# A change to a kernel

A Trainium2 kernel in raw Bass. Each change is traced through the code before it is run; then its result is given, and at the end why.

## The inputs

From the reference program:

~~~python
kernel_name = 'mk_adaln_d1_jaxref_r8_8e0eb6'
~~~

The reference program's inputs, by name, type and shape:

~~~text
L0_attn_x: float32 [8, 512, 128]
L0_attn_Wq: float32 [128, 128]
L0_attn_bq: float32 [128]
L0_attn_Wk: float32 [128, 128]
L0_attn_bk: float32 [128]
L0_attn_Wv: float32 [128, 128]
L0_attn_bv: float32 [128]
L0_attn_Wo: float32 [128, 128]
L0_attn_bo: float32 [128]
L0_attn_Wpk: float32 [128, 128]
L0_attn_bpk: float32 [128]
L0_attn_Wpq: float32 [128, 128]
L0_attn_bpq: float32 [128]
L0_attn_rel_emb: float32 [128, 128]
L0_ffn_gate_w: float32 [8, 128]
L0_ffn_expert_gate: float32 [8, 352, 128]
L0_ffn_expert_up: float32 [8, 352, 128]
L0_ffn_expert_down: float32 [8, 128, 352]
L0_ffn_shared_gate: float32 [352, 128]
L0_ffn_shared_up: float32 [352, 128]
L0_ffn_shared_down: float32 [128, 352]
L0_c: float32 [8, 128]
L0_wmod: float32 [128, 768]
~~~

## The kernel

This version passes the check below. Parts that the changes do not touch are left out, as marked.

~~~python
import numpy as np
import concourse.bass as bass
from concourse import mybir
from contextlib import ExitStack
F32 = mybir.dt.float32
BF16 = mybir.dt.bfloat16
ALU = mybir.AluOpType
ACT = mybir.ActivationFunctionType
AX = mybir.AxisListType
B, T, C = 8, 512, 128
H, D = 16, 8
P = 128
NB = T // P
R = P // D
NA = P // R
SPAN = 64
E, F = 8, 352
NE = E + 1
FC = [(0, 128), (128, 128), (256, 96)]
NF = len(FC)
SCALE = float(1.0 / np.sqrt(np.float32(D * 3)))
EPS = 1e-5
EW = 256
WIN = 256
SLOTS = 4
QUAD = 4
CHUNKS = NB * H // QUAD
C2P_SLOTS = 4
HG = 4
SEL = P // NB
VW = H * (D + 1) + SEL - D - 1
PARTS = (0, 0), (0, 1), (1, 0), (1, 1), (0, 2), (2, 0)
QK_ROWS = len(PARTS) * D
CONST = 64
ROWS = CONST + 9
TAB_V = (-48, -112)
TAB_W = 176
CHAIN = 96
FIRST_HEAD = 4
CHAIN_PREP = 1
def adaln_layer(nc, x, wq, wk, wv, wo, wpk, wpq, rel, rel_rev, cols, bv, gate_w, w_gate, w_up,
# ... lines 42 to 44 left out
    with ctx:
        def sb(name, shape, dt=F32):
            return ctx.enter_context(nc.sbuf_tensor(name, shape, dt))
        def sem(name):
            return ctx.enter_context(nc.semaphore(name))
        parts_dram = nc.dram_tensor("parts", [3, P, 2, T], BF16, kind="Internal").ap()
        ends_dram = nc.dram_tensor("end_parts", [3, 2 * H, 2, T], BF16, kind="Internal").ap()
        pk_dram = nc.dram_tensor("pk_parts", [3, P, P], BF16, kind="Internal").ap()
        skew_dram = nc.dram_tensor("c2p_windows", [H * NB * P * WIN + P], F32, kind="Internal")
        rows_dram = nc.dram_tensor("position_rows", [P, 2, EW], F32, kind="Internal")
# ... lines 55 to 68 left out
        eps_sb = sb("eps_sb", [P, 1])
        one_sb = sb("one_sb", [P, 1])
        fixed_sb = sb("fixed_sb", [ROWS, 3])
        spread_in = sb("spread_in", [QK_ROWS, P])
        spread_sb = sb("spread_sb", [QK_ROWS, P], BF16)
# ... lines 74 to 88 left out
        e_part = [p[0:2 * H, :, :] for p in part]
        q_rows = sb("q_rows", [ROWS, H, T], BF16)
        k_rows = [sb(f"k_rows{side}", [ROWS, H, T], BF16) for side in range(2)]
        gather_sb = sb("gather_sb", [P, SEL])
        win = sb("win", [P, SLOTS, NB, WIN])
# ... lines 94 to 121 left out
        ps = ctx.enter_context(nc.psum_tensor("ps", [P, 8, T], F32))
        ORDER = 0, 1, 2, 3
        def bank_of(h, n):
            return (h % 2) * NB if n == ORDER[0] else ORDER.index(n)
        PT0, XB, VB = 5, 7, 4
        RAW_BANK = XB, VB
        MEAN1, VAR1 = 1, 2
        loads, tabs, parts_out = sem("loads"), sem("tabs"), sem("parts_out")
        pk_out, pk_stacked, q_stacked = sem("pk_out"), sem("pk_stacked"), sem("q_stacked")
        fixed_loaded, rows_set = sem("fixed_loaded"), sem("rows_set")
        consts = sem("consts")
        setup_pe, setup_dve, setup_act = sem("setup_pe"), sem("setup_dve"), sem("setup_act")
        rows_out = sem("rows_out")
        chain, chain_prep, chain_setup, split_chain = (sem(n) for n in ("chain", "chain_prep", "chain_setup", "split_chain"))
# ... lines 136 to 139 left out
        qk_done, v_done, eq_done, ek_done = (sem(n) for n in ("qk_done", "v_done", "eq_done", "ek_done"))
# ... lines 141 to 154 left out
        LOADS = 20
        N_STACK = 2 * len(PARTS) + 12
        RAW_EXPERT = 4
        def raw_chunk(e, slot):
            return (e - RAW_EXPERT) * (NF + 1) + slot
        RAW_END = RAW_EXPERT + CHUNKS // (NF + 1)
        assert RAW_END <= NE
        def batches(eng, body):
            with eng.Fori(0, B - 1) as b:
                body(b, False)
            body(B - 1, True)
        block = ctx.enter_context(nc.Block())
        @block.sync
        def _(sp):
            sp.dma_start(fixed_sb[:, :], fixed).then_inc(fixed_loaded, 16)
            for dst, src in ((rel_sb[:, 0, :], rel), (rel_sb[:, 1, :], rel_rev), (cols_sb[:, :], cols),
                             (w_in[:, 3, :], wpk), (w_in[:, 4, :], wpq), (c_sb[:, :], c),
# ... lines 172 to 194 left out
            sp.wait_ge(pk_out, 16)
            for j, (iq, ik) in enumerate(PARTS):
                sp.dma_start(pk_rows[D * j:D * j + D, :, :],
                             pk_dram[ik].rearrange("(h d) s -> d h s", d=D)).then_inc(pk_stacked, 16)
            def load_window(h):
                sp.dma_start(win[:, h % SLOTS, :, :], bass.AP(skew_dram, h * NB * P * WIN, [[WIN, P], [P * WIN, NB], [1, WIN]])).then_inc(win_in[h % SLOTS], 16)
            def prepare(n):
# ... lines 202 to 214 left out
                sp.wait_ge(s_ps, n_heads)
                for j, (iq, ik) in enumerate(PARTS):
                    sp.dma_start(q_rows[D * j:D * j + D, :, :],
                                 parts_dram[iq, :, 0, :].rearrange("(h d) t -> d h t", d=D)).then_inc(q_stacked, 16)
                for j, (iq, ik) in enumerate(PARTS):
                    for rows in k_rows:
                        sp.dma_start(rows[D * j:D * j + D, :, :],
                                     parts_dram[ik, :, 1, :].rearrange("(h d) t -> d h t", d=D)).then_inc(stacked, 16)
                sp.wait_ge(e_parts, n1)
                for i in range(3):
                    sp.dma_start(ends_dram[i], e_part[i]).then_inc(parts_out, 16)
                for c in range(CHUNKS):
# ... lines 227 to 235 left out
                    if c < 3:
                        for side in range(2):
                            hs = slice(side * H, side * H + H)
                            for rows, r, col in ((q_rows, CONST + 3 * side + c, 0), (k_rows[side], CONST + 6 + c, 1)):
                                sp.dma_start(rows[r:r + 1, :, :],
                                             ends_dram[c, hs, col, :].rearrange("(o h) t -> o h t", o=1)).then_inc(stacked, 16)
                    if c == C2P_SLOTS + 1:
# ... lines 243 to 246 left out
                for k in range(C2P_SLOTS):
                    sp.wait_ge(c2p_out[k], c2p_waits[1])
            sp.wait_ge(rows_set, 3)
            prepare(0)
            for dst, src in ((wg_sb[:, :, :], w_gate), (wu_sb[:, :, :], w_up),
# ... lines 252 to 274 left out
        def _(pe):
            def mm(o, l, r_, start=True, stop=True):
                return pe.matmul(o, l, r_, start=start, stop=stop)
# ... lines 278 to 285 left out
            def expand_k(hn, bank):
                mm(ps[:, bank, :], spread_sb[:, :], k_rows[0][0:QK_ROWS, hn, :]).then_inc(xk_ps, 1)
            def prep_mean(n):
                pe.wait_ge(x_loaded, n * 16 + 16)
                mm(ps[:, MEAN1, :], ones_c[:, :], x_in[:, :]).then_inc(mean1, 1)
            def prep_var(n):
                pe.wait_ge(sq1s, n + 1)
                mm(ps[:, VAR1, :], ones_c[:, :], rstd1).then_inc(var1, 1)
            def prep_qk(n):
                pe.wait_ge(h1s, n + 1)
                mm(ps[:, XB, :], w_in[:, 0, :], hT[:, :]).then_inc(q_ps, 1)
                mm(ps[:, VB, :], w_in[:, 1, :], hT[:, :]).then_inc(k_ps, 1)
            def prep_v_ends(n):
                pe.wait_ge(qk_done, n + 1)
                for t in range(NB):
                    last = mm(ps[:, XB, t * P:(t + 1) * P], hT[:, t * P:(t + 1) * P], w_in[:, 2, :])
                last.then_inc(v_ps, 1)
                mm(ps[0:2 * H, VB, :], ends[:, 0, :], qk[:, 0, :]).then_inc(eq_ps, 1)
            def prep_ends_k(n):
                pe.wait_ge(v_done, n + 1)
                mm(ps[0:2 * H, XB, :], ends[:, 1, :], qk[:, 1, :]).then_inc(ek_ps, 1)
            def prep_raw(n, c):
                g, i = divmod(c, NB)
                if c == 0:
                    pe.wait_ge(q_stacked, n * (16 * len(PARTS)) + 16 * len(PARTS))
                    pe.wait_ge(ek_done, n + 1)
                elif c == 1:
                    pe.wait_ge(eq_done, n + 1)
                else:
                    pe.wait_ge(c2p_done, n * CHUNKS + c - 1)
                for j in range(QUAD):
                    h = g * QUAD + j
                    last = mm(ps[:, RAW_BANK[c % 2], j * P:(j + 1) * P], q_rows[0:QK_ROWS, h, i * P:(i + 1) * P],
                              pk_rows[:, h, :])
                last.then_inc(raw_ps, 1)
            def start_heads(n):
                pe.wait_ge(stacked, n * (16 * N_STACK) + 16 * N_STACK)
                pe.wait_ge(c2p_done, n * CHUNKS + CHUNKS)
                expand_k(0, XB)
            pe.wait_ge(setup_dve, 5)
            for stage in (prep_mean, prep_var, prep_qk, prep_v_ends, prep_ends_k):
                stage(0)
            pe.wait_ge(pk_stacked, 16 * len(PARTS))
            for c in range(CHUNKS):
                prep_raw(0, c)
            def scores_base(h, n, i, start, stop, keys=(0, P), side=None):
                j = (i + n) % NB
                side = side if side is not None else int(j > i)
                o = ps[:, bank_of(h, n), i * P + keys[0]:i * P + keys[1]]
                return mm(o, q_rows[:, h, i * P:(i + 1) * P], k_rows[side][:, h, j * P + keys[0]:j * P + keys[1]], start, stop)
            def scores_first(b, h):
                part = ps[:, bank_of(h, 0), :].rearrange("p (i k) -> p i k", i=NB)
                for i in range(NB):
                    scores_base(h, 0, i, i == 0, False, (0, SPAN), 0)
                    scores_base(h, 0, i, False, False, (SPAN, P), 1)
                pe.wait_ge(xk_done, b * H + h + 1)
                kx = k_exps[h % 2][:, :].rearrange("p (n k) -> p n k", n=NB)
                for q0 in (0, P // 2):
                    for a in range(NA):
                        side = int(a >= NA // 2)
                        v = q0 - R * a - TAB_V[side]
                        last = mm(part[q0:q0 + P // 2, :, R * a:R * a + R], tab[side][:, h, v:v + P // 2],
                                  kx[:, :, R * a:R * a + R], False, a == NA - 1)
                last.then_inc(s_ps, 1)
            def scores_rest(b, h):
                if h > 0:
                    pe.wait_ge(exp_done, b * (H * NB) + h * NB)
                kx = k_exps[h % 2][:, :].rearrange("p (n k) -> p n k", n=NB)
                for n in ORDER[1:]:
                    part = ps[:, bank_of(h, n), :].rearrange("p (i k) -> p i k", i=NB)
                    wrap = 0 if n == 3 else NB - 1
                    order = [i for i in range(NB) if i != wrap]
                    for i in order:
                        scores_base(h, n, i, i == order[0], False)
                    if n == 1:
                        for a in range(NA // 2):
                            ks, v = slice(R * a, R * a + R), SPAN - R * a - P - TAB_V[1]
                            mm(part[SPAN:P, 0:NB - 1, ks], tab[1][:, h, v:v + SPAN], kx[:, 1:NB, ks], False, False)
                    if n == 3:
                        for a in range(NA // 2, NA):
                            ks, v = slice(R * a, R * a + R), P - R * a - TAB_V[0]
                            mm(part[0:SPAN, 1:NB, ks], tab[0][:, h, v:v + SPAN], kx[:, 0:NB - 1, ks], False, False)
                    scores_base(h, n, wrap, False, True).then_inc(s_ps, 1)
            def transpose_probs(b, h, i):
                pe.wait_ge(exp_done, b * (H * NB) + h * NB + i + 1)
                if i >= 2:
                    pe.wait_ge(t_dve, b * (2 * H) + 2 * h + i - 1)
                elif h > 0:
                    pe.wait_ge(t_act, b * (2 * H) + 2 * (h - 1) + i + 1)
                for n in range(NB):
                    j = (i + n) % NB
                    last = pe.transpose(ps[:, PT0 + i % 2, j * P:(j + 1) * P], probs[:, h % 2, i, bank_of(h, n) - h % 2, :], id_sb[:, :])
                last.then_inc(t_ps, 1)
            def times_v(b, h):
                if h + 3 < H:
                    pe.wait_ge(xk_done, b * H + h + 4)
                elif h > 0:
                    pe.wait_ge(pv_copied, b * H + h)
                pe.wait_ge(t_dve, b * (2 * H) + 2 * h + 2)
                pe.wait_ge(t_act, b * (2 * H) + 2 * h + 2)
                for j in range(NB):
                    last = mm(ps[SEL * j:SEL * (j + 1), XB, :], v_sb[:, j, (D + 1) * h:(D + 1) * h + SEL], pT_sb[:, j, :])
                last.then_inc(pv_ps, 1)
            def sum_blocks(b, g):
                pe.wait_ge(pv_copied, b * H + (g + 1) * HG)
                for h in range(HG):
                    last = mm(ps[SEL * h:SEL * (h + 1), VB, :], gather_sb[:, :], pv_part[h][:, :])
                last.then_inc(sum_ps, 1)
            def transpose_context(b, g):
                pe.wait_ge(rows_copied, b * (H // HG) + g + 1)
                for i in range(NB):
                    last = pe.transpose(ps[:, VB, i * P:(i + 1) * P], ctx_rows[:, g % 2, i * P:(i + 1) * P], id_sb[:, :])
                last.then_inc(cq_ps, 1)
            def first_head(n):
                scores_first(n, 0)
                scores_rest(n, 0)
                pe.wait_ge(xk_done, n * H + 1)
                expand_k(1, XB)
            def second_head(n):
                scores_first(n, 1)
                pe.wait_ge(xk_done, n * H + 2)
                expand_k(2, XB)
            start_heads(0)
            pe.wait_ge(tabs, 16 * 2 * H)
            first_head(0)
            second_head(0)
            def body(b, last_batch):
                for h in range(1, H + 2):
                    if h < H:
                        scores_rest(b, h)
                    if h > HG and h % HG == 2 and h < H:
                        sum_blocks(b, h // HG - 1)
                    if h >= 2:
                        times_v(b, h - 2)
                    if h > HG and h % HG == 2:
                        transpose_context(b, h // HG - 1)
                    if h <= H:
                        transpose_probs(b, h - 1, 0)
                        transpose_probs(b, h - 1, 1)
                    if h < H - 1:
                        if h > HG and h % HG == 2:
                            pe.wait_ge(ctx_done, b * (H // HG) + h // HG)
                        scores_first(b, h + 1)
                    if h < H - 2:
                        if h >= 2:
                            pe.wait_ge(pv_copied, b * H + h - 1)
                        else:
                            pe.wait_ge(xk_done, b * H + h + 2)
                        expand_k(h + 2, XB)
                    if h <= H:
                        transpose_probs(b, h - 1, 2)
                        transpose_probs(b, h - 1, 3)
                    if not last_batch and h == H:
                        prep_mean(b + 1)
                if not last_batch:
                    prep_var(b + 1)
                sum_blocks(b, H // HG - 1)
                transpose_context(b, H // HG - 1)
                pe.wait_ge(ctx_done, (b + 1) * (H // HG))
                for i in range(NB):
                    last = pe.transpose(ps[:, PT0, i * P:(i + 1) * P], ctx_sb[:, i, :], id_sb[:, :])
                last.then_inc(ct_ps, 1)
                pe.wait_ge(ct_done, b + 1)
                mm(ps[:, PT0 + 1, :], w_in[:, 5, :], ctxT[:, :]).then_inc(wo_ps, 1)
                pe.wait_ge(x1_done, b + 1)
                mm(ps[:, PT0, :], ones_c[:, :], x1[:, :]).then_inc(mean2, 1)
                pe.wait_ge(sq2s, b + 1)
                mm(ps[:, PT0 + 1, :], ones_c[:, :], rstd2[:, :]).then_inc(var2, 1)
                pe.wait_ge(h2s, b + 1)
                for t in range(NB):
                    last = mm(ps[:, PT0, t * E:(t + 1) * E], h2[:, t * P:(t + 1) * P], gw_sb[:, :])
                last.then_inc(lg_ps, 1)
                preps = [] if last_batch else [prep_v_ends, prep_ends_k]
                def up(e):
                    for f, (f0, fn) in enumerate(FC):
                        u = e * NF + f
                        if u >= 2:
                            pe.wait_ge(hid_done, b * (NE * NF) + u - 1)
                        if not last_batch and RAW_EXPERT <= e < RAW_END:
                            prep_raw(b + 1, raw_chunk(e, f))
                        mm(ps[0:fn, u % 2, :], wg_sb[:, e, f0:f0 + fn], h2[:, :])
                        mm(ps[0:fn, 2 + u % 2, :], wu_sb[:, e, f0:f0 + fn], h2[:, :]).then_inc(gu_ps, 1)
                def down(e):
                    pe.wait_ge(hid_done, b * (NE * NF) + (e + 1) * NF)
                    if e >= 2:
                        pe.wait_ge(acc_done, b * NE + e - 1)
                    if e == 0:
                        pe.wait_ge(gate_in, b + 1)
                    for t in range(NB):
                        for f, (f0, fn) in enumerate(FC):
                            last = mm(ps[:, PT0 + e % 2, t * C:(t + 1) * C], hid[0:fn, (e % 2) * NF + f, t * P:(t + 1) * P],
                                      wd_sb[0:fn, e, f, :], f == 0, f == NF - 1)
                    last.then_inc(dn_ps, 1)
                pe.wait_ge(ffn_loads, 16 * 5)
                up(0)
                if not last_batch:
                    prep_qk(b + 1)
                for e in range(NE):
                    if not last_batch and e == NE - 2:
                        start_heads(b + 1)
                    if not last_batch and e == NE - 1:
                        pe.wait_ge(hid_done, (b + 1) * (NE * NF))
                        first_head(b + 1)
                    if e + 1 < NE:
                        up(e + 1)
                        if not last_batch and RAW_EXPERT <= e + 1 < RAW_END:
                            prep_raw(b + 1, raw_chunk(e + 1, NF))
                    down(e)
                    if e < len(preps):
                        preps[e](b + 1)
                if not last_batch:
                    second_head(b + 1)
                pe.wait_ge(acc_done, (b + 1) * NE)
                for t in range(NB):
                    last = pe.transpose(ps[:, PT0 + 1, t * P:(t + 1) * P], acc[:, t, :], id_sb[:, :])
                last.then_inc(at_ps, 1)
                pe.wait_ge(y_done, b + 1)
            batches(pe, body)
        @block.scalar
        def _(act):
            act.wait_ge(loads, 16 * LOADS)
            act.activation(mod_in[:, :], c_sb[:, :], ACT.Silu).then_inc(setup_act, 1)
            act.wait_ge(consts, 1)
            def square(n, cent, sq, xc, rstd):
                act.wait_ge(cent, n + 1)
                act.activation(rstd, xc, ACT.Square).then_inc(sq, 1)
            def log_var(n, var, done, rstd, bank):
                act.wait_ge(var, n + 1)
                act.activation(rstd, ps[:, bank, :], ACT.Ln, bias=eps_sb[:, 0:1]).then_inc(done, 1)
            def exp_half(n, done, rstd):
                act.wait_ge(done, n * 2 + 1)
                act.activation(rstd, rstd, ACT.Exp, scale=-0.5).then_inc(done, 1)
            square(0, cent1, sq1s, xc1, rstd1)
            log_var(0, var1, rstd1s, rstd1, VAR1)
            exp_half(0, rstd1s, rstd1)
            def copy_probs(b, h, i):
                act.wait_ge(t_ps, b * (H * NB) + h * NB + i + 1)
                act.activation(pT_sb[:, :, i * P:(i + 1) * P], ps[:, PT0 + i % 2, :].rearrange("p (n q) -> p n q", n=NB),
                               ACT.Copy).then_inc(t_act, 1)
            def copy_rows(b, g):
                act.wait_ge(sum_ps, b * (H // HG) + g + 1)
                act.activation(ctx_rows[:, g % 2, :], ps[:, VB, :], ACT.Copy).then_inc(rows_copied, 1)
            def exps(b, h):
                act.wait_ge(max_done, b * H + h + 1)
                for i in range(NB):
                    act.activation(probs[:, h % 2, i, :, :], ps[:, h % 2:h % 2 + NB, i * P:(i + 1) * P], ACT.Exp,
                                   bias=neg_max[:, h % 2, i:i + 1]).then_inc(exp_done, 1)
            exps(0, 0)
            def body(b, last_batch):
                for h in range(H + 2):
                    if h > HG and h % HG == 2:
                        copy_rows(b, h // HG - 1)
                    if h >= 2:
                        if (h - 2) % HG >= 2:
                            act.wait_ge(res_loaded, b * 16 + 16)
                        act.wait_ge(pv_ps, b * H + h - 1)
                        act.activation(pv_part[(h - 2) % HG][:, :], ps[:, XB, :], ACT.Copy).then_inc(pv_copied, 1)
                    if 0 < h < H:
                        exps(b, h)
                    if 1 <= h <= H:
                        copy_probs(b, h - 1, 2)
                        copy_probs(b, h - 1, 3)
                    if not last_batch and h == H:
                        square(b + 1, cent1, sq1s, xc1, rstd1)
                copy_rows(b, H // HG - 1)
                if not last_batch:
                    log_var(b + 1, var1, rstd1s, rstd1, VAR1)
                square(b, cent2, sq2s, xc2[:, :], rstd2[:, :])
                log_var(b, var2, rstd2s, rstd2[:, :], PT0 + 1)
                exp_half(b, rstd2s, rstd2[:, :])
                if not last_batch:
                    exp_half(b + 1, rstd1s, rstd1)
                act.wait_ge(gate_in, b + 1)
                act.activation(gp[:, :, :], gl[:, :, :], ACT.Exp).then_inc(gate_exp, 1)
                def silu(e):
                    for f, (f0, fn) in enumerate(FC):
                        u = e * NF + f
                        act.wait_ge(gu_ps, b * (NE * NF) + u + 1)
                        if u >= 2:
                            act.wait_ge(hid_done, b * (NE * NF) + u - 1)
                        act.activation(sg[0:fn, u % 2, :], ps[0:fn, u % 2, :], ACT.Silu).then_inc(silu_done, 1)
                silu(0)
                for e in range(NE):
                    if e + 1 < NE:
                        silu(e + 1)
                if not last_batch:
                    act.wait_ge(dn_ps, (b + 1) * NE)
                    exps(b + 1, 0)
            batches(act, body)
        @block.gpsimd
        def _(pool):
            pool.memset(one_sb[:, :], 1.0)
            pool.wait_ge(fixed_loaded, 16)
            for i in range(2):
                pool.tensor_copy(k_rows[i][:, :, :], fixed_sb[:, 1 + i:2 + i].unsqueeze(2).to_broadcast([ROWS, H, T])).then_inc(rows_set, 1)
            one_b = one_sb[:, :].unsqueeze(2).to_broadcast([P, 2, T])
            def split(parts, src, rest, n, before, done_sem):
                for i in range(3):
                    value = src if i == 0 else rest
                    ins = pool.tensor_tensor(parts[i], value, one_b[0:value.shape[0]], ALU.mult)
                    if i == 2:
                        ins.then_inc(done_sem, 1)
                        pool.wait_ge(done_sem, n + 1)
                        return
                    ins.then_inc(split_chain, 1)
                    pool.wait_ge(split_chain, n * 8 + before + 2 * i + 1)
                    pool.tensor_tensor(rest, value, parts[i], ALU.subtract).then_inc(split_chain, 1)
                    pool.wait_ge(split_chain, n * 8 + before + 2 * i + 2)
            def split_batch(n):
                pool.wait_ge(h1s, n + 1)
                pool.wait_ge(qk_done, n + 1)
                if not isinstance(n, int):
                    pool.wait_ge(parts_out, n * 96)
                split([p[:, :, :] for p in part], qk[:, :, :], norm1[:, :, :], n, 0, qk_parts)
                pool.wait_ge(eq_done, n + 1)
                pool.wait_ge(ek_done, n + 1)
                pool.wait_ge(parts_out, n * 96 + 48)
                split(e_part, ends_qk, ends_qk, n, 4, e_parts)
            pool.wait_ge(rows_set, 3)
            split_batch(0)
            with pool.Fori(1, B) as n:
                split_batch(n)
        @block.vector
        def _(dve):
            dve.wait_ge(fixed_loaded, 16)
            dve.tensor_copy(q_rows[:, :, :], fixed_sb[:, 0:1].unsqueeze(2).to_broadcast([ROWS, H, T])).then_inc(rows_set, 1)
            dve.memset(ones_c[:, :], 1.0 / C)
            dve.memset(v_sb[:, :, :], 1.0)
            dve.memset(win[:, :, :, :], 0.0).then_inc(win_zero, 1)
            dve.memset(eps_sb[:, :], EPS).then_inc(consts, 1)
            dve.wait_ge(loads, 16 * LOADS)
            dve.tensor_copy(spread_sb[:, :], spread_in[:, :]).then_inc(consts, 1)
            done = [0]
            def link_setup(ins):
                done[0] += 1
                ins.then_inc(chain_setup, 1)
                dve.wait_ge(chain_setup, done[0])
            dve.wait_ge(setup_pe, 1)
            link_setup(dve.tensor_copy(mods[:, :, :].rearrange("p b i -> p i b"),
                                 ps[:, 0, 0:6 * B].rearrange("p (i b) -> p i b", i=6)))
            for i in (1, 4):
                link_setup(dve.tensor_scalar(mods[:, :, i], mods[:, :, i], 1.0, None, ALU.add))
            for i in (2, 5):
                g = mods[:, :, i]
                link_setup(dve.tensor_scalar(mod_t[:, :, 0], g, 0.0, 2.0, ALU.is_ge, ALU.mult))
                link_setup(dve.tensor_scalar(mod_t[:, :, 0], mod_t[:, :, 0], 1.0, None, ALU.subtract))
                link_setup(dve.scalar_tensor_tensor(mod_t[:, :, 1], g, -1.0, g, ALU.mult, ALU.max))
                link_setup(dve.tensor_scalar(mod_t[:, :, 1], mod_t[:, :, 1], 0.25, None, ALU.max))
                link_setup(dve.tensor_tensor(g, mod_t[:, :, 0], mod_t[:, :, 1], ALU.mult))
            link_setup(dve.tensor_copy(mod_next[:, :], mods[:, 0, :]))
            dve.wait_ge(setup_pe, 3)
            for k, col in enumerate((2, 3)):
                link_setup(dve.tensor_scalar(pos[:, k, :], ps[:, 1 + k, 0:P], cols_sb[:, col:col + 1], None, ALU.add))
            end = [[pos[:, 0, 0:1], pos[:, 0, P - 1:P]], [pos[:, 1, P - 1:P], pos[:, 1, 0:1]]]
            for k, scale in enumerate((1.0, SCALE)):
                for side in range(2):
                    dve.tensor_scalar(ends[:, k, side * H:(side + 1) * H], own_sb[:, :], end[k][side], scale,
                                      ALU.mult, ALU.mult)
            lead = EW // 2 - SPAN + 1
            for side in range(2):
                row = ext[:, side, :]
                link_setup(dve.tensor_scalar(row[:, lead:lead + P], pos[:, 1, :], end[1][side], None, ALU.subtract))
                dve.tensor_copy(row[:, 0:lead], row[:, lead:lead + 1].to_broadcast([P, lead])).then_inc(setup_dve, 1)
                dve.tensor_copy(row[:, lead + P:EW], row[:, lead + P - 1:lead + P].to_broadcast([P, EW - lead - P])).then_inc(setup_dve, 1)
            link_setup(dve.tensor_copy(mod_t[:, 0, 0:1], end[0][1]))
            link_setup(dve.tensor_scalar(pos[:, 0, :], pos[:, 0, :], mod_t[:, 0, 0:1], None, ALU.subtract))
            rest = xc2[:, 0:P]
            for i in range(3):
                value = pos[:, 0, :] if i == 0 else rest
                if i < 2:
                    link_setup(dve.tensor_copy(pk_part[:, i, :], value))
                    link_setup(dve.tensor_tensor(rest, value, pk_part[:, i, :], ALU.subtract))
                else:
                    dve.tensor_copy(pk_part[:, i, :], value).then_inc(setup_dve, 1)
            pchain = [0]
            def step(ins, n):
                pchain[0] += 1
                ins.then_inc(chain_prep, 1)
                dve.wait_ge(chain_prep, n * CHAIN_PREP + pchain[0])
            def prep_centre(n):
                pchain[0] = 0
                dve.wait_ge(mean1, n + 1)
                dve.tensor_tensor(xc1, x_in[:, :], ps[:, MEAN1, :], ALU.subtract).then_inc(cent1, 1)
            def prep_norm(n):
                dve.wait_ge(rstd1s, n * 2 + 2)
                step(dve.tensor_tensor(xc1, xc1, rstd1, ALU.mult), n)
                dve.tensor_scalar(hT[:, :], xc1, mod_next[:, 1:2], mod_next[:, 0:1], ALU.mult, ALU.add).then_inc(h1s, 1)
            def prep_qk(n):
                dve.wait_ge(q_ps, n + 1)
                dve.tensor_scalar(qk[:, 0, :], ps[:, XB, :], cols_sb[:, 0:1], SCALE, ALU.add, ALU.mult)
                dve.wait_ge(k_ps, n + 1)
                dve.tensor_scalar(qk[:, 1, :], ps[:, VB, :], cols_sb[:, 1:2], None, ALU.add).then_inc(qk_done, 1)
            def prep_v_ends(n):
                dve.wait_ge(v_ps, n + 1)
                dve.tensor_tensor(v_heads[:, :, :, 0:D],
                                  ps[:, XB, :].rearrange("p (n h d) -> p n h d", n=NB, h=H),
                                  bv_sb[:, :].rearrange("p (h d) -> p h d", h=H).unsqueeze(1).to_broadcast([P, NB, H, D]),
                                  ALU.add).then_inc(v_done, 1)
                dve.wait_ge(eq_ps, n + 1)
                dve.tensor_copy(ends_qk[:, 0, :], ps[0:2 * H, VB, :]).then_inc(eq_done, 1)
            def prep_ends_k(n):
                dve.wait_ge(ek_ps, n + 1)
                dve.tensor_copy(ends_qk[:, 1, :], ps[0:2 * H, XB, :]).then_inc(ek_done, 1)
            place_b = place_sb[:, :].unsqueeze(1).to_broadcast([P, T // R, R])
            def expand_k(n, h, bank):
                dve.wait_ge(xk_ps, n * H + h + 1)
                dve.tensor_tensor(k_exps[h % 2][:, :].rearrange("p (a r) -> p a r", r=R),
                                  ps[:, bank, :].rearrange("p (a r) -> p a r", r=R), place_b, ALU.mult).then_inc(xk_done, 1)
            def make_c2p(n, c):
                dve.wait_ge(raw_ps, n * CHUNKS + c + 1)
                if not isinstance(n, int) or c >= C2P_SLOTS:
                    dve.wait_ge(c2p_out[c % C2P_SLOTS], n * (16 * CHUNKS // C2P_SLOTS) + (c // C2P_SLOTS) * 16)
                for j in range(QUAD):
                    row = ps[:, RAW_BANK[c % 2], j * P:(j + 1) * P]
                    last = dve.scalar_tensor_tensor(c2p[:, c % C2P_SLOTS, j, :], mask_sb[:, :], row[:, 0:1], row,
                                                    ALU.mult, ALU.add)
                last.then_inc(c2p_done, 1)
            prep_centre(0)
            prep_norm(0)
            prep_qk(0)
            prep_v_ends(0)
            prep_ends_k(0)
            assert pchain[0] == CHAIN_PREP, pchain
            for c in range(CHUNKS):
                make_c2p(0, c)
            expand_k(0, 0, XB)
            at = [0, 0]
            def signal(ins):
                at[1] += 1
                ins.then_inc(chain, 1)
                return at[1]
            def wait_for(number):
                dve.wait_ge(chain, at[0] * CHAIN + number)
            def link(ins):
                wait_for(signal(ins))
            def max_of(b, h, n):
                dve.wait_ge(s_ps, b * (H * NB) + h * NB + ORDER.index(n) + 1)
                return dve.tensor_reduce(mx[:, h % 2, n, :], part_n(h, n), AX.X, ALU.max)
            def part_n(h, n):
                return ps[:, bank_of(h, n), :].rearrange("p (i k) -> p i k", i=NB)
            def first_add(b, h):
                dve.wait_ge(win_in[h % SLOTS], b * (16 * H // SLOTS) + 16 * (h // SLOTS) + 16)
                dve.wait_ge(s_ps, b * (H * NB) + h * NB + 1)
                return signal(dve.tensor_tensor(part_n(h, 0), part_n(h, 0), win[:, h % SLOTS, :, SPAN:SPAN + P], ALU.add))
            def head_max(b, h):
                w = win[:, h % SLOTS, :, :]
                dve.wait_ge(s_ps, b * (H * NB) + h * NB + ORDER.index(1) + 1)
                part = part_n(h, 1)[:, 0:NB - 1, 0:SPAN]
                added1 = signal(dve.tensor_tensor(part, part, w[:, 0:NB - 1, SPAN + P:WIN], ALU.add))
                max_of(b, h, 2)
                dve.wait_ge(s_ps, b * (H * NB) + h * NB + ORDER.index(3) + 1)
                part = part_n(h, 3)[:, 1:NB, SPAN:P]
                added3 = signal(dve.tensor_tensor(part, part, w[:, 1:NB, 0:SPAN], ALU.add))
                wait_for(added1)
                max_of(b, h, 1)
                wait_for(added3)
                link(max_of(b, h, 3))
                dve.tensor_reduce(neg_max[:, h % 2, :], mx[:, h % 2, :, :].rearrange("p n i -> p i n"), AX.X, ALU.max,
                                  negate=True).then_inc(max_done, 1)
            def first_head(b):
                wait_for(first_add(b, 0))
                max_of(b, 0, 0)
                head_max(b, 0)
                expand_k(b, 1, XB)
            first_head(0)
            assert at[1] == FIRST_HEAD
            def body(b, last_batch):
                at[:] = b, FIRST_HEAD
                link(dve.tensor_copy(mod_cur[:, :], mods[:, bass.ds(b, 1), :].rearrange("p a i -> p (a i)")))
                def copy_probs(h, i):
                    dve.wait_ge(t_ps, b * (H * NB) + h * NB + i + 1)
                    dve.tensor_copy(pT_sb[:, :, i * P:(i + 1) * P],
                                    ps[:, PT0 + i % 2, :].rearrange("p (n q) -> p n q", n=NB)).then_inc(t_dve, 1)
                def context(g):
                    dve.wait_ge(cq_ps, b * (H // HG) + g + 1)
                    v = ps[:, VB, :].rearrange("p (i h d) -> p i h d", i=NB, h=HG)
                    link(dve.reciprocal(rsum[:, :, :], v[:, :, :, D]))
                    dve.tensor_tensor(ctx_sb[:, :, g * HG * D:(g + 1) * HG * D].rearrange("p i (h d) -> p i h d", h=HG),
                                      v[:, :, :, 0:D], rsum[:, :, :].unsqueeze(3).to_broadcast([P, NB, HG, D]),
                                      ALU.mult).then_inc(ctx_done, 1)
                for h in range(H + 1):
                    if 0 < h < H:
                        head_max(b, h)
                    if h > HG and h % HG == 2:
                        context(h // HG - 1)
                    if h > 0:
                        copy_probs(h - 1, 0)
                        copy_probs(h - 1, 1)
                    if h < H - 1:
                        added = first_add(b, h + 1)
                    if h < H - 2:
                        expand_k(b, h + 2, XB)
                    if h < H - 1:
                        wait_for(added)
                        max_of(b, h + 1, 0)
                if not last_batch:
                    link(dve.tensor_copy(mod_next[:, :], mods[:, bass.ds(b + 1, 1), :].rearrange("p a i -> p (a i)")))
                    prep_centre(b + 1)
                context(H // HG - 1)
                n = b + 1
                dve.wait_ge(ct_ps, b + 1)
                dve.tensor_copy(ctxT[:, :], ps[:, PT0, :]).then_inc(ct_done, 1)
                dve.wait_ge(wo_ps, b + 1)
                link(dve.tensor_scalar(x1[:, :], ps[:, PT0 + 1, :], cols_sb[:, 4:5], mod_cur[:, 2:3], ALU.add, ALU.mult))
                dve.wait_ge(res_loaded, b * 16 + 16)
                dve.tensor_tensor(x1[:, :], x1[:, :], x_res[:, :], ALU.add).then_inc(x1_done, 1)
                dve.wait_ge(x1_done, b + 1)
                dve.wait_ge(mean2, b + 1)
                dve.tensor_tensor(xc2[:, :], x1[:, :], ps[:, PT0, :], ALU.subtract).then_inc(cent2, 1)
                dve.wait_ge(rstd2s, b * 2 + 2)
                link(dve.tensor_tensor(xc2[:, :], xc2[:, :], rstd2[:, :], ALU.mult))
                dve.tensor_scalar(h2[:, :], xc2[:, :], mod_cur[:, 4:5], mod_cur[:, 3:4], ALU.mult, ALU.add).then_inc(h2s, 1)
                if not last_batch:
                    prep_norm(n)
                def hidden(e, chunks=range(NF)):
                    for f in chunks:
                        fn = FC[f][1]
                        u = e * NF + f
                        if not last_batch and RAW_EXPERT <= e < RAW_END:
                            make_c2p(n, raw_chunk(e, f))
                        dve.wait_ge(silu_done, b * (NE * NF) + u + 1)
                        if e >= 2:
                            dve.wait_ge(dn_ps, b * NE + e - 1)
                        dve.tensor_tensor(hid[0:fn, (e % 2) * NF + f, :], sg[0:fn, u % 2, :], ps[0:fn, 2 + u % 2, :],
                                          ALU.mult).then_inc(hid_done, 1)
                    if not last_batch and RAW_EXPERT <= e < RAW_END:
                        make_c2p(n, raw_chunk(e, NF))
                def add_expert(e):
                    dve.wait_ge(dn_ps, b * NE + e + 1)
                    if e > 0:
                        dve.wait_ge(acc_done, b * NE + e)
# ... lines 817 to 825 left out
                def wide_(a):
                    return a.unsqueeze(2).to_broadcast([P, NB, E])
                idx = index_sb[:, :].unsqueeze(1).to_broadcast([P, NB, E])
                dve.wait_ge(lg_ps, b + 1)
                link(dve.tensor_copy(g1[:, :, :], ps[:, PT0, 0:NB * E].rearrange("p (n e) -> p n e", e=E)))
# ... lines 831 to 873 left out
def shape_constants():
    r = np.arange(P)
    q, row = np.arange(QK_ROWS), np.arange(ROWS)
    key_parts = [k for _, k in PARTS]
    first = np.array([k not in key_parts[:j] for j, k in enumerate(key_parts)])
    return {
        "ident": np.eye(P, dtype=np.float32),
# ... lines 881 to 889 left out
def kernel(**inputs):
# ... lines 891 to 912 left out
    ins = [nc.dram_tensor("in_" + k, v.shape, F32, kind="ExternalInput").ap() for k, v in arrays.items()]
    out = nc.dram_tensor("out", [B, C, T], F32, kind="ExternalOutput").ap()
# ... lines 915 to 918 left out
~~~

## The check

Each version is built for the chip and then run in the instruction-level simulator with its race detector on. The run must end, and the outputs must be finite and agree with the reference within bounds. A version can fail by a data race, a semaphore race, a deadlock, NaN or inf, wrong values, a read of memory that it has not written, or a refusal by the build. The simulator fills memory that was never written with NaN and refuses most reads of bytes that still belong to an earlier tile.

## Change 1, to the kernel above

~~~diff
--- before.py
+++ after.py
@@ -503,6 +503,8 @@
             batches(pe, body)
         @block.scalar
         def _(act):
+            act.wait_ge(fixed_loaded, 16)
+            act.activation(k_rows[1][:, :, :], fixed_sb[:, 2:3].unsqueeze(2).to_broadcast([ROWS, H, T]), ACT.Copy).then_inc(rows_set, 1)
             act.wait_ge(loads, 16 * LOADS)
             act.activation(mod_in[:, :], c_sb[:, :], ACT.Silu).then_inc(setup_act, 1)
             act.wait_ge(consts, 1)
@@ -574,10 +576,6 @@
             batches(act, body)
         @block.gpsimd
         def _(pool):
-            pool.memset(one_sb[:, :], 1.0)
-            pool.wait_ge(fixed_loaded, 16)
-            for i in range(2):
-                pool.tensor_copy(k_rows[i][:, :, :], fixed_sb[:, 1 + i:2 + i].unsqueeze(2).to_broadcast([ROWS, H, T])).then_inc(rows_set, 1)
             one_b = one_sb[:, :].unsqueeze(2).to_broadcast([P, 2, T])
             def split(parts, src, rest, n, before, done_sem):
                 for i in range(3):
@@ -601,18 +599,19 @@
                 pool.wait_ge(ek_done, n + 1)
                 pool.wait_ge(parts_out, n * 96 + 48)
                 split(e_part, ends_qk, ends_qk, n, 4, e_parts)
-            pool.wait_ge(rows_set, 3)
             split_batch(0)
             with pool.Fori(1, B) as n:
                 split_batch(n)
         @block.vector
         def _(dve):
-            dve.wait_ge(fixed_loaded, 16)
-            dve.tensor_copy(q_rows[:, :, :], fixed_sb[:, 0:1].unsqueeze(2).to_broadcast([ROWS, H, T])).then_inc(rows_set, 1)
+            dve.memset(one_sb[:, :], 1.0)
             dve.memset(ones_c[:, :], 1.0 / C)
             dve.memset(v_sb[:, :, :], 1.0)
             dve.memset(win[:, :, :, :], 0.0).then_inc(win_zero, 1)
             dve.memset(eps_sb[:, :], EPS).then_inc(consts, 1)
+            dve.wait_ge(fixed_loaded, 16)
+            for i, rows in enumerate((q_rows, k_rows[0])):
+                dve.tensor_copy(rows[:, :, :], fixed_sb[:, i:i + 1].unsqueeze(2).to_broadcast([ROWS, H, T])).then_inc(rows_set, 1)
             dve.wait_ge(loads, 16 * LOADS)
             dve.tensor_copy(spread_sb[:, :], spread_in[:, :]).then_inc(consts, 1)
             done = [0]
~~~

### Trace

1. The diff, hunk by hunk.
 - Scalar hunk: ACT gains `act.wait_ge(fixed_loaded, 16)` and a Copy activation from `fixed_sb[:, 2:3]` into `k_rows[1]`, bf16 [73, 16, 512], with `rows_set` +1.
 - Pool hunk, first part: it loses the `one_sb` memset, the `fixed_loaded` wait and both `k_rows` copies (two `rows_set` increments).
 - Pool hunk, second part: it loses `pool.wait_ge(rows_set, 3)` before `split_batch(0)`.
 - Vector hunk: DVE gains the `one_sb` memset. Its `fixed_loaded` wait moves below the four other memsets, and a loop copies columns 0 and 1 into `q_rows` and `k_rows[0]`, each with `rows_set` +1.

2. ACT operand legality. The output is SBUF bf16 on partitions 0 to 72 and the input is SBUF F32 on the same partitions, with broadcast free dims. There are 16*512 = 8192 elements per partition; the Trainium skill's ScalarE page gives a 64K free-dim limit for SBUF. `ACT.Copy` is already used in `copy_probs`. The column is 2, where the old loop used `1 + i` with i = 1, so the same constant lands in the same buffer. Input steps of zero in both free dims are plain access-pattern steps.

3. Does the ACT read come after the load? The source is written by `sp.dma_start(fixed_sb[:, :], fixed).then_inc(fixed_loaded, 16)`, the first DMA on SP and the only printed increment of that semaphore. The new wait for 16 is its full count. Closed.

4. Columns on DVE. The loop's trip 0 copies `fixed_sb[:, 0:1]` to `q_rows`; trip 1 copies `fixed_sb[:, 1:2]` to `k_rows[0]`. The old code used column 0 for `q_rows` and column 1 for `k_rows[0]`. They are identical. The loop name `rows` is local, and later DVE code in view uses `row`.

5. The count of `rows_set`. Before, Pool gave 2 and DVE 1. Now DVE gives 2 and ACT 1, again 3. The remaining printed wait is `sp.wait_ge(rows_set, 3)` before `prepare(0)`. Since 3 is the whole total, no subset of increments from the two engines can satisfy it, so arrival order is immaterial.

6. Can the row fills collide with the stack DMAs? SP writes `q_rows[D * j:D * j + D]` and `rows[D * j:D * j + D]` inside `prepare`, and `prepare(0)` is called after the wait for 3. All three fills have then completed, as each increment sits on its own filling instruction. PE's first `q_rows` read follows `q_stacked` 96; `k_rows` reads in `expand_k(0, XB)` follow `stacked` 16*24 = 384. Both counts come from DMAs issued after that wait, so constant rows 64 to 72 are settled too. Part of `prepare` is left out, but the call point is printed.

7. The removed Pool waits. What did they guard? `fixed_loaded` guarded Pool's own copies, now gone. `rows_set` 3 held back `split_batch(0)`, and with it the use of `one_sb`. The first Pool multiply now reads `one_b` on partitions 0 to 127, written by DVE's memset without an increment. Is that read ordered? Before it, `split_batch(0)` waits `h1s` 1 and `qk_done` 1. Both are raised by DVE, in `prep_norm(0)` and `prep_qk(0)`, far behind the memset in DVE's own program.

8. Does a later DVE completion cover the earlier memset? The skill calls the DVE queue strict FIFO and says that the next op does not start until the pipe empties, with a warning for same-engine read-after-write without a semaphore. Here the reader is Pool, and between the memset and `h1s` DVE passes many completion waits, for example each `link_setup` waiting `chain_setup`. The memset has drained well before `h1s` rises. `split(e_part, ...)` reads `one_b[0:32]` later, and n = 1 to 7 in the Fori reread unchanged bytes. `one_sb` has no other writer in view.

9. Deadlock. Does anything wait in a circle at start? DVE's memsets wait for nothing, so `win_zero` and `consts` 1 come earlier than before. DVE then needs `fixed_loaded`, raised by SP's first DMA, and `loads`. ACT needs `fixed_loaded`, then `loads`, then runs Silu. SP reaches `rows_set` 3 behind waits such as `pk_out`, which need DVE setup; DVE and ACT do their fills ahead of that setup without needing SP beyond its early loads. SP's lines 172 to 194 are left out; the fills need only a DMA printed before them.

10. Neighbours and space. DVE's two copies and the memsets write disjoint buffers and read none of each other's. ACT's Copy and the following Silu share no bytes. No allocation changes. Pool no longer writes SBUF before the split.

11. The riskiest new access is Pool's read of `one_sb`, closed by `pool.wait_ge(h1s, n + 1)` behind drained DVE work; the fills are closed by `sp.wait_ge(rows_set, 3)`. No fault was found, so the forecast is that the version passes.

Verdict before the run: it passes the check (chance of passing: 94 in 100).

### Result

The version passed the check.

## Why change 1 passed

A near version failed with a data race:

~~~text
RaceCondition: Single-core race (core 0)
READ(one_sb) without proper synchronization with prior op WRITE(one_sb) which is Pool instruction #5, but this READ is only synchronized with Pool instructions through #4.
Prior Instruction I-4883 :  PL Memset out=[dt.float32@one_sb_set:[[1, 128], [1, 1]]] mode=Const constant=1065353216 
Current Instruction I-4886 :  PL TensorTensor wait:S[qk_done]>=1 out=[dt.bfloat16@part0_set:[[1024, 128], [1, 1024]]] in=[dt.float32@qk_set:[[1024, 128], [1, 1024]], dt.float32@one_sb_set:[[1, 128], [0, 2], [0, 512]]] op=AluOpType.mult  update:S[split_chain]++1
~~~

From that version to this one:

~~~diff
--- before.py
+++ after.py
@@ -577,5 +577,4 @@
         @block.gpsimd
         def _(pool):
-            pool.memset(one_sb[:, :], 1.0)
             one_b = one_sb[:, :].unsqueeze(2).to_broadcast([P, 2, T])
             def split(parts, src, rest, n, before, done_sem):
@@ -606,4 +605,5 @@
         @block.vector
         def _(dve):
+            dve.memset(one_sb[:, :], 1.0)
             dve.memset(ones_c[:, :], 1.0 / C)
             dve.memset(v_sb[:, :, :], 1.0)
~~~

The weakest point is Pool's first read of `one_sb`. The change deletes `pool.wait_ge(rows_set, 3)`, which in the passing kernel also ordered Pool's own `pool.memset(one_sb[:, :], 1.0)`. That wait counted the `rows_set` increments of two Pool copies issued after the memset.

The near version kept the memset on Pool without that wait. Its message names Pool instruction #5, Memset I-4883, against TensorTensor I-4886, with Pool synchronized only through #4. Pool's remaining waits, `h1s` and `qk_done`, count DVE work and do not cover the memset.

Moving the write to `dve.memset(one_sb[:, :], 1.0)` makes those same waits cover it. DVE raises `h1s` in `prep_norm(0)` and `qk_done` in `prep_qk(0)`, after the memset and after many completion waits such as those in `link_setup`. The rule comes from the message: program order on Pool does not order a read after a Pool write, so a completion wait or an explicit drain must.

The row fills stay ordered too. Two DVE copies and one ACT copy make the three increments that `sp.wait_ge(rows_set, 3)` needs before `prepare(0)`.

On a chip. No chip run of this version is shown, and a pass in the simulator leaves that open.

The trace in hindsight. Steps 7 and 8 decided it: Pool's read waits on `h1s` and `qk_done`, raised by DVE well behind the moved memset. Step 5 settled the count of three for SP, and step 6 the row fills. The pass settles, in the simulator, that nothing waits in a circle at start, which step 9 argued with SP lines left out. Step 6 also leaned on a partly printed `prepare`, though its call point is printed. Step 7 listed `rows_set` 3 as guarding `one_sb` but did not say that it ordered Pool's own memset against Pool's own read, the order that the near version lost.

To carry over. When a wait is removed from a Pool stream, check whether it also ordered an earlier Pool write against a later Pool read. If that write moves to another engine, find the remaining wait whose increment follows it there on a compute instruction.
